# A change to a kernel

A Trainium2 kernel in Tile for eight cores. Each change is traced through the code before it is run; then its result is given, and at the end why.

## The inputs

From the reference program:

~~~python
kernel_name = 'mk_prb_d2_jaxref_r4_730af6'
~~~

The reference program's inputs, by name, type and shape, before any split over the cores:

~~~text
L0_attn_x: bfloat16 [1, 4096, 256]
L0_attn_W_q: bfloat16 [256, 256]
L0_attn_W_k: bfloat16 [256, 256]
L0_attn_W_v: bfloat16 [256, 256]
L0_attn_W_g: bfloat16 [256, 256]
L0_attn_W_o: bfloat16 [256, 256]
L0_attn_log_decay: bfloat16 [256]
L0_ffn_expert_sel: bfloat16 [16, 256]
L0_ffn_keys: bfloat16 [16, 256, 128]
L0_ffn_values: bfloat16 [16, 128, 256]
L1_attn_Wg: bfloat16 [4, 256, 256]
L1_attn_bg: bfloat16 [4, 256]
L1_attn_Wv: bfloat16 [4, 256, 256]
L1_attn_bv: bfloat16 [4, 256]
L1_attn_Wd: bfloat16 [4, 256, 256]
L1_attn_bd: bfloat16 [4, 256]
L1_attn_gate_W: bfloat16 [256, 4]
L1_ffn_gate_w: bfloat16 [8, 256]
L1_ffn_gate_b: bfloat16 [8]
L1_ffn_expert_bias: bfloat16 [8]
L1_ffn_w1: bfloat16 [8, 256, 1024]
L1_ffn_b1: bfloat16 [8, 1024]
L1_ffn_w2: bfloat16 [8, 1024, 256]
L1_ffn_b2: bfloat16 [8, 256]
~~~

## The kernel

This version passes the check below. Lines that stand in the diff are not repeated here, as marked.

~~~python
from contextlib import ExitStack
# ... lines 2 to 7 stand in the diff
I32 = mybir.dt.int32
A = mybir.AluOpType
ACT = mybir.ActivationFunctionType
AX = mybir.AxisListType
NT = 4
NB = 15
NS = NB * 64
GROUPS = [list(range(8))]
def input_shard_spec():
    return {"L0_attn_x": (None, ("core_a", "core_b", "hbm"), None)}
def kernel(tc, ins, outs):
    nc = tc.nc
    ins = {k: v[:] for k, v in ins.items()}
    out = outs[0]
    x_in = ins["L0_attn_x"]
    pid = nc.vector.partition_id()
    with ExitStack() as st:
        cp = st.enter_context(tc.sbuf_pool(name="const", bufs=1))
        wp = st.enter_context(tc.sbuf_pool(name="work", bufs=1))
        sp = st.enter_context(tc.sbuf_pool(name="stream", bufs=3))
        dp = st.enter_context(tc.tile_pool(name="dram", bufs=1, space=bass.MemoryType.DRAM))
        pm = st.enter_context(tc.psum_pool(name="pm", bufs=4))
        pa = st.enter_context(tc.psum_pool(name="pa", bufs=1))
        ps = st.enter_context(tc.psum_pool(name="ps", bufs=2))
        def sb(shape, dt, name, pool=wp, tag=None):
            return pool.tile(shape, dt, name=name, tag=tag or name)
        def mm(o, l, r, start, stop):
            return nc.tensor.matmul(o, l, r, start=start, stop=stop, skip_group_check=True)
        x = sb([128, NT, 256], BF, "x")
# ... lines 37 to 48 stand in the diff
        ld = sb([128, 1], BF, "ld", cp)
        nc.scalar.dma_start(out=ld[:], in_=ins["L0_attn_log_decay"][0:1].partition_broadcast(128))
        keys = sb([128, 16, 2, 128], BF, "keys", tag="T4a")
        for q in range(2):
# ... lines 53 to 106 stand in the diff
                self.xn = sb([128, NT, 256], BF, name + "xn")
                self.xT = sb([128, 2, 512], BF, name + "xT")
                self.mv = sb([128, NT, 2], F32, name + "mv")
                self.rs = sb([128, NT], F32, name + "rs")
            def stats(self, js):
                for j in js:
                    st6 = sp.tile([128, 6], F32, name="st6")
                    nc.vector.bn_stats(out=st6[:], in_=self.src[:, j])
                    nc.vector.bn_aggr(out=self.mv[:, j], in_=st6[:])
                s = slice(js[0], js[-1] + 1)
                nc.vector.tensor_scalar(out=self.rs[:, s], in0=self.mv[:, s, 1], scalar1=1e-5, scalar2=None, op0=A.add)
                nc.gpsimd.tensor_tensor(out=self.rs[:, s], in0=self.rs[:, s], in1=mhalf[:, s], op=A.pow)
            def norm(self, js, copy):
                for j in js:
                    nc.vector.tensor_scalar(out=self.xn[:, j], in0=self.src[:, j], scalar1=self.mv[:, j, 0:1], scalar2=self.rs[:, j:j + 1], op0=A.subtract, op1=A.mult)
                n = len(js)
                ptt = ps.tile([128, 2, n, 128], BF, name="pt")
                for i, j in enumerate(js):
                    for k in range(2):
                        nc.tensor.transpose(ptt[:, k, i], self.xn[:, j, k::2], ident[:])
                copy(out=self.xT[:, :, js[0] * 128:(js[-1] + 1) * 128], in_=ptt[:].rearrange("p k j t -> p k (j t)"))
        ln1 = LN(x, "a")
        for js in ((0, 1), (2, 3)):
            ln1.stats(js)
# ... lines 131 to 158 stand in the diff
            after_sel(nc.sync.dma_start(out=w1[:, e:e + 2], in_=ins["L1_ffn_w1"][e:e + 2].rearrange("e (p k) f -> p e k f", k=2)))
            after_sel(nc.sync.dma_start(out=w2[:, e:e + 2], in_=ins["L1_ffn_w2"][e:e + 2].rearrange("e (f p) d -> p e f d", p=128)))
        YT = sb([128, 2, 512], BF, "YT")
        gate = sb([128, 2, 512], BF, "gate")
        for o in range(2):
            p = pm.tile([128, 512], F32, name="mm")
            for k in range(2):
                mm(p[:], Msb[:, k, o::2], xT[:, k], start=(k == 0), stop=(k == 1))
            nc.scalar.copy(out=YT[:, o], in_=p[:])
        V = sb([128, NT, 256], BF, "V")
        for j2 in range(2):
            p = pm.tile([128, 2, 256], F32, name="mm")
            for j in range(2):
                for k in range(2):
                    jj = j2 * 2 + j
                    mm(p[:, j], xT[:, k, jj * 128:(jj + 1) * 128], wT["v"][:, k], start=(j == 0 and k == 0), stop=(j == 1 and k == 1))
            nc.vector.tensor_copy(out=V[:, j2 * 2:j2 * 2 + 2], in_=p[:])
        for o in range(2):
            p = pm.tile([128, 512], F32, name="mm")
            for k in range(2):
                mm(p[:], wT["g"][:, k, o * 128:(o + 1) * 128], xT[:, k], start=(k == 0), stop=(k == 1))
            nc.scalar.activation(out=gate[:, o], in_=p[:], func=ACT.Sigmoid)
        ST = sb([128, NT, 128], BF, "ST")
        p = pm.tile([128, NT, 128], F32, name="mm")
        for j in range(NT):
            for k in range(2):
                mm(p[:, j], xT[:, k, j * 128:(j + 1) * 128], YT[:, k, j * 128:(j + 1) * 128], start=(j == 0 and k == 0), stop=(j == NT - 1 and k == 1))
        nc.vector.tensor_tensor(out=ST[:], in0=p[:], in1=dmask[:].unsqueeze(1).broadcast_to([128, NT, 128]), op=A.mult)
        gO = sb([128, 2, 512], BF, "gO")
        for o in range(2):
            p = pm.tile([128, NT, 128], F32, name="mm")
            for j in range(NT):
# ... lines 191 to 230 stand in the diff
        ln2.norm((3,), nc.scalar.copy)
        xn2 = ln2.xn
        U = sb([128, 128], BF, "U", cp)
        nc.gpsimd.affine_select(out=U[:], in_=ones[:], pattern=[[1, 128]], compare_op=A.is_ge, fill=0.0, base=-1, channel_multiplier=-1)
        def iota(shape, dt, name, pattern, base, cm):
            t = sb(shape, dt, name, cp)
            nc.gpsimd.iota(t[:], pattern=pattern, base=base, channel_multiplier=cm, allow_small_or_imprecise_dtypes=True)
            return t
# ... lines 239 to 249 stand in the diff
            for k in range(2):
                mm(p[:, j, 0:8], xT2[:, k, j * 128:(j + 1) * 128], smT[:, k, 16:24], start=(j == 0 and k == 0), stop=False)
                mm(p[:, j, 8:12], xT2[:, k, j * 128:(j + 1) * 128], gW[:, k], start=False, stop=False)
            for i in range(2):
                mm(p[:, j, 0:8], ones[0:1, :], gb[:, i], start=False, stop=(j == NT - 1 and i == 1))
        nc.vector.tensor_copy(out=lg[:], in_=p[:])
        def top1(v, n, name):
            mx = sb([128, NT], F32, name + "mx")
            c = sb([128, NT, n], F32, name + "c")
            m2 = sb([128, NT], F32, name + "m2")
            hot = sb([128, NT, n], BF if n == 8 else F32, name + "h")
            def b(t):
                return t[:].unsqueeze(2).broadcast_to([128, NT, n])
            nc.vector.tensor_reduce(out=mx[:], in_=v, axis=AX.X, op=A.max)
            nc.vector.tensor_tensor(out=c[:], in0=v, in1=b(mx), op=A.is_equal)
            nc.vector.tensor_tensor(out=c[:], in0=c[:], in1=rev[:, 8 - n:8].unsqueeze(1).broadcast_to([128, NT, n]), op=A.mult)
            nc.vector.tensor_reduce(out=m2[:], in_=c[:], axis=AX.X, op=A.max)
            nc.vector.tensor_tensor(out=hot[:], in0=c[:], in1=b(m2), op=A.is_equal)
            return mx, hot
        _, oh = top1(lg[:, :, 0:8], 8, "oh")
        pr = pm.tile([128, NT + 1, 8], F32, name="mm")
        seq = []
        for j in range(NT):
            seq += [(j, ones, i) for i in range(j)] + [(j, U, j)]
        seq += [(NT, ones, i) for i in range(NT)]
        for n, (j, l, i) in enumerate(seq):
            mm(pr[:, j], l[:], oh[:, i], start=(n == 0), stop=(n == len(seq) - 1))
        rk = sb([128, NT + 1, 8], F32, "rk")
        nc.vector.tensor_copy(out=rk[:], in_=pr[:])
        ge = sb([128, 8, 7], F32, "ge")
        nc.vector.tensor_tensor(out=ge[:], in0=rk[:, NT].unsqueeze(2).broadcast_to([128, 8, 7]), in1=k64[:].unsqueeze(1).broadcast_to([128, 8, 7]), op=A.is_gt)
        ob = sb([128, 8], F32, "ob")
# ... lines 282 to 293 stand in the diff
        nc.vector.tensor_tensor(out=cst[:], in0=cst[:], in1=e64[:], op=A.subtract)
        def b8(t):
            return t[:].unsqueeze(1).broadcast_to([128, NT, 8])
        po = sb([128, NT, 8], F32, "po")
        nc.vector.scalar_tensor_tensor(out=po[:], in0=rk[:, 0:NT], scalar=64.0, in1=b8(cst), op0=A.is_ge, op1=A.mult)
        nc.vector.tensor_tensor(out=po[:], in0=po[:], in1=rk[:, 0:NT], op=A.add)
        nc.vector.tensor_tensor(out=po[:], in0=po[:], in1=b8(e64), op=A.add)
        nc.vector.tensor_tensor(out=po[:], in0=po[:], in1=oh[:], op=A.mult)
        pos = sb([128, NT], F32, "pos")
        nc.vector.tensor_reduce(out=pos[:], in_=po[:], axis=AX.X, op=A.add)
        pos16 = sb([128, NT], F16, "pos16")
        nc.vector.tensor_copy(out=pos16[:], in_=pos[:])
        P = []
        for j in range(NT):
# ... lines 308 to 327 stand in the diff
        nc.vector.scalar_tensor_tensor(out=g4b[:], in0=h1[:], scalar=-3e38, in1=g4, op0=A.mult, op1=A.add)
        t2, h2 = top1(g4b[:], 4, "g2")
        dlt = sb([128, NT], F32, "dlt")
        wA = sb([128, NT], F32, "wA")
        wB = sb([128, NT], F32, "wB")
        nc.vector.tensor_tensor(out=dlt[:], in0=t1[:], in1=t2[:], op=A.subtract)
        nc.scalar.activation(out=wA[:], in_=dlt[:], func=ACT.Sigmoid)
        nc.scalar.activation(out=wB[:], in_=dlt[:], func=ACT.Sigmoid, scale=-1.0)
        comb = sb([128, NT, 4], BF, "comb")
        nc.vector.tensor_tensor(out=h1[:], in0=h1[:], in1=wA[:].unsqueeze(2).broadcast_to([128, NT, 4]), op=A.mult)
        nc.vector.tensor_tensor(out=h2[:], in0=h2[:], in1=wB[:].unsqueeze(2).broadcast_to([128, NT, 4]), op=A.mult)
# ... lines 339 to 371 stand in the diff
            for k in range(2):
                p = pm.tile([128, 512], F32, name="mm")
                for j in range(NT):
                    mm(p[:, 0:hi - lo], xn2[:, j, k::2], P[j][:, lo:hi], start=(j == 0), stop=(j == NT - 1))
                (nc.scalar.copy if k else nc.vector.tensor_copy)(out=xg[k][:, lo:hi], in_=p[:, 0:hi - lo])
        ohT = sb([8, 512], BF, "ohT", tag="selT")
        pt = ps.tile([8, 512], BF, name="pt")
        for j in range(NT):
            nc.tensor.transpose(pt[:, j * 128:(j + 1) * 128], oh[:, j], ident[:])
        nc.vector.tensor_copy(out=ohT[:], in_=pt[:])
        pb = pm.tile([128, NT, 128], F32, name="mm")
        for j in range(NT):
            mm(pb[:, j], pos16[:, j:j + 1].broadcast_to([128, 128]), id16[:], start=(j == 0), stop=(j == NT - 1))
        posb = sb([128, 512], F16, "posb", tag="ST")
        nc.scalar.copy(out=posb[:], in_=pb[:].rearrange("p j t -> p (j t)"))
        PT = sb([128, 8, 512], BF, "PT", tag="T10")
        for s_ in range(8):
            nc.vector.tensor_scalar(out=PT[:, s_], in0=posb[:], scalar1=sidx[:, s_:s_ + 1], scalar2=None, op0=A.is_equal)
        combb = sb([128, 4, 512], BF, "combb", tag="r1")
        for m in range(4):
            p = pm.tile([128, NT, 128], F32, name="mm")
# ... lines 393 to 408 stand in the diff
            nc.scalar.activation(out=hT[:], in_=hb[:], func=ACT.Relu)
            return hT
        def down(s_, hts):
            py = ps.tile([128, 256], F32, name="pt")
            for f in range(8):
                for i, hT in enumerate(hts):
# ... lines 415 to 433 stand in the diff
            nc.vector.tensor_tensor(out=car[:, r + 1], in0=car[:, r], in1=rcv[:, r, 0:8], op=A.mult)
            nc.vector.tensor_tensor(out=car[:, r + 1], in0=car[:, r + 1], in1=rcv[:, r, 8:16], op=A.add)
        cin = sb([128, 8], F32, "cin")
        nc.vector.tensor_copy(out=cin[:], in_=car[:, bass.ds(pid, 1), :].rearrange("p a c -> p (a c)"))
        hw = sb([128, 8, 512], BF, "hw", tag="T11")
# ... lines 439 to 455 stand in the diff
~~~

## The check

Each version is built for the chip and then run in the instruction-level simulator with its race detector on. The run must end, and the outputs must be finite and agree with the reference within bounds. A version can fail by a data race, a semaphore race, a deadlock, NaN or inf, wrong values, a read of memory that it has not written, or a refusal by the build. The simulator fills memory that was never written with NaN and refuses most reads of bytes that still belong to an earlier tile. Tile gives a tile its slot at its first write; tiles of one tag take their slots in the order in which the code first writes them, while other ready work may be reordered; a deadlock over slots is found when the kernel is built.

## Change 1, to the kernel above

~~~diff
--- before.py
+++ after.py
@@ -2,6 +2,8 @@
 import concourse.bass as bass
 import concourse.tile as tile
 from concourse import mybir
+from concourse.libnrt import PhysicalAddress
+from concourse.replica_groups import get_dma_mask_from_physical, logical_to_physical_core_id
 BF = mybir.dt.bfloat16
 F32 = mybir.dt.float32
 F16 = mybir.dt.float16
@@ -37,12 +39,12 @@
         xr = x_in[0].rearrange("(j p) d -> p j d", p=128)
         nc.sync.dma_start(out=x[:, 0:2], in_=xr[:, 0:2])
         nc.scalar.dma_start(out=x[:, 2:4], in_=xr[:, 2:4])
+        W5 = sb([128, 5, 2, 256], BF, "W5", cp)
         w5 = {}
-        for n in ("g", "v", "q", "k", "o"):
-            t = sb([128, 2, 256], BF, "w_" + n, cp)
+        for i, n in enumerate(("q", "k", "g", "v", "o")):
             src = ins["L0_attn_W_" + n]
-            nc.sync.dma_start(out=t[:], in_=src.rearrange("(o p) d -> p o d", p=128) if n == "o" else src.rearrange("(p o) d -> p o d", o=2))
-            w5[n] = t
+            w5[n] = W5[:, i]
+            nc.sync.dma_start(out=w5[n], in_=src.rearrange("(o p) d -> p o d", p=128) if n == "o" else src.rearrange("(p o) d -> p o d", o=2))
         sm24 = sb([24, 256], BF, "sm24", cp)
         nc.scalar.dma_start(out=sm24[0:16, :], in_=ins["L0_ffn_expert_sel"])
         nc.scalar.dma_start(out=sm24[16:24, :], in_=ins["L1_ffn_gate_w"])
@@ -53,54 +55,14 @@
             nc.sync.dma_start(out=keys[:, q * 8:(q + 1) * 8], in_=ins["L0_ffn_keys"][q * 8:(q + 1) * 8].rearrange("e (p k) h -> p e k h", k=2))
         vals = sb([128, 16, 256], BF, "vals", tag="T4b")
         nc.sync.dma_start(out=vals[:], in_=ins["L0_ffn_values"].rearrange("e h v -> h e v"))
-        b24 = sb([24, 128], BF, "b24", cp)
-        for i, n in enumerate(("bg", "bv", "bd")):
-            nc.scalar.dma_start(out=b24[i * 8:(i + 1) * 8, :], in_=ins["L1_attn_" + n].rearrange("m (h p) -> (m h) p", p=128))
-        b1n = sb([64, 128], BF, "b1n", cp)
-        nc.scalar.dma_start(out=b1n[:], in_=ins["L1_ffn_b1"].rearrange("e (f p) -> (e f) p", p=128))
-        b2 = sb([8, 256], BF, "b2", cp)
-        nc.gpsimd.dma_start(out=b2[:], in_=ins["L1_ffn_b2"])
-        gW = sb([128, 2, 4], BF, "gW", cp)
-        nc.gpsimd.dma_start(out=gW[:], in_=ins["L1_attn_gate_W"].rearrange("(p k) m -> p k m", k=2))
-        gb = sb([1, 2, 8], BF, "gb", cp)
-        nc.gpsimd.dma_start(out=gb[:, 0], in_=ins["L1_ffn_gate_b"].unsqueeze(0))
-        nc.gpsimd.dma_start(out=gb[:, 1], in_=ins["L1_ffn_expert_bias"].unsqueeze(0))
         ones = sb([128, 128], BF, "ones", cp)
         nc.vector.memset(ones[:], 1.0)
+        mhalf = sb([128, NT], F32, "mhalf", cp)
+        nc.vector.memset(mhalf[:], -0.5)
+        warm = sb([128, 1], F32, "warm", cp)
+        nc.scalar.activation(out=warm[:], in_=mhalf[:, 0:1], func=ACT.Sigmoid)
         ident = sb([128, 128], BF, "ident", cp)
         nc.gpsimd.affine_select(out=ident[:], in_=ones[:], pattern=[[1, 128]], compare_op=A.is_equal, fill=0.0, base=0, channel_multiplier=-1)
-        m01 = sb([128, 128], BF, "m01", cp)
-        nc.gpsimd.affine_select(out=m01[:], in_=ones[:], pattern=[[1, 128]], compare_op=A.is_ge, fill=0.0, base=0, channel_multiplier=-1)
-        nc.gpsimd.affine_select(out=m01[:], in_=m01[:], pattern=[[-32, 4], [0, 32]], compare_op=A.is_ge, fill=0.0, base=0, channel_multiplier=1)
-        mhalf = sb([128, NT], F32, "mhalf", cp)
-        nc.vector.memset(mhalf[:], -0.5)
-        dec = sb([128, 1], F32, "dec", cp)
-        nc.scalar.activation(out=dec[:], in_=ld[:], func=ACT.Sigmoid)
-        dmask = sb([128, 128], F32, "dmask", cp)
-        dstep = sb([128, 128], F32, "dstep", cp)
-        nc.vector.tensor_scalar(out=dstep[:], in0=m01[:], scalar1=dec[:], scalar2=None, op0=A.mult)
-        nc.vector.tensor_tensor_scan(out=dmask[:], data0=dstep[:], data1=ident[:], initial=0.0, op0=A.mult, op1=A.add)
-        wT = {}
-        for n in ("g", "v", "o"):
-            t = sb([128, 2, 256], BF, "wT_" + n, cp)
-            pt = ps.tile([128, 2, 256], BF, name="pt")
-            for o in range(2):
-                for k in range(2):
-                    nc.tensor.transpose(pt[:, k, o * 128:(o + 1) * 128], w5[n][:, o, k::2], ident[:])
-            nc.scalar.copy(out=t[:], in_=pt[:])
-            wT[n] = t
-        smT = sb([128, 2, 24], BF, "smT", cp)
-        pt = ps.tile([128, 2, 24], BF, name="pt")
-        for k in range(2):
-            nc.tensor.transpose(pt[:, k], sm24[:, k::2], ident[0:24, 0:24])
-        nc.scalar.copy(out=smT[:], in_=pt[:])
-        bT = sb([128, 88], F32, "bT", cp)
-        Msb = sb([128, 2, 256], BF, "Msb", cp)
-        pM = pm.tile([128, 2, 256], F32, name="mm")
-        for d1 in range(2):
-            for o in range(2):
-                mm(pM[:, d1], w5["q"][:, o, d1::2], w5["k"][:, o], start=(d1 == 0 and o == 0), stop=(d1 == 1 and o == 1))
-        nc.scalar.copy(out=Msb[:], in_=pM[:])
         class LN:
             def __init__(self, src, name):
                 self.src = src
@@ -131,28 +93,72 @@
         ln1.norm((0, 1), nc.scalar.copy)
         ln1.norm((2, 3), nc.vector.tensor_copy)
         xT = ln1.xT
+        smT = sb([128, 2, 24], BF, "smT", cp)
+        pt = ps.tile([128, 2, 24], BF, name="pt")
+        for k in range(2):
+            nc.tensor.transpose(pt[:, k], sm24[:, k::2], ident[0:24, 0:24])
+        nc.scalar.copy(out=smT[:], in_=pt[:])
+        Msb = sb([128, 2, 256], BF, "Msb", cp)
+        pM = pm.tile([128, 2, 256], F32, name="mm")
+        for d1 in range(2):
+            for o in range(2):
+                mm(pM[:, d1], w5["q"][:, o, d1::2], w5["k"][:, o], start=(d1 == 0 and o == 0), stop=(d1 == 1 and o == 1))
+        nc.scalar.copy(out=Msb[:], in_=pM[:])
+        wT = {}
+        for n in ("v", "g", "o"):
+            t = sb([128, 2, 256], BF, "wT_" + n, cp)
+            pt = ps.tile([128, 2, 256], BF, name="pt")
+            for o in range(2):
+                for k in range(2):
+                    nc.tensor.transpose(pt[:, k, o * 128:(o + 1) * 128], w5[n][:, o, k::2], ident[:])
+            nc.scalar.copy(out=t[:], in_=pt[:])
+            wT[n] = t
+        m01 = sb([128, 128], BF, "m01", cp)
+        nc.gpsimd.affine_select(out=m01[:], in_=ones[:], pattern=[[1, 128]], compare_op=A.is_ge, fill=0.0, base=0, channel_multiplier=-1)
+        nc.gpsimd.affine_select(out=m01[:], in_=m01[:], pattern=[[-32, 4], [0, 32]], compare_op=A.is_ge, fill=0.0, base=0, channel_multiplier=1)
+        dec = sb([128, 1], F32, "dec", cp)
+        nc.scalar.activation(out=dec[:], in_=ld[:], func=ACT.Sigmoid)
+        dmask = sb([128, 128], F32, "dmask", cp)
+        dstep = sb([128, 128], F32, "dstep", cp)
+        nc.vector.tensor_scalar(out=dstep[:], in0=m01[:], scalar1=dec[:], scalar2=None, op0=A.mult)
+        nc.vector.tensor_tensor_scan(out=dmask[:], data0=dstep[:], data1=ident[:], initial=0.0, op0=A.mult, op1=A.add)
         r1 = sb([128, NT, 256], F32, "r1")
         for j in range(NT):
             nc.gpsimd.tensor_scalar(out=r1[:, j], in0=x[:, j], scalar1=ln1.mv[:, j, 0:1], scalar2=ln1.rs[:, j:j + 1], op0=A.subtract, op1=A.mult)
             nc.gpsimd.tensor_tensor(out=r1[:, j], in0=r1[:, j], in1=x[:, j], op=A.add)
+        b24 = sb([24, 128], BF, "b24", cp)
+        for i, n in enumerate(("bg", "bv", "bd")):
+            nc.gpsimd.dma_start(out=b24[i * 8:(i + 1) * 8, :], in_=ins["L1_attn_" + n].rearrange("m (h p) -> (m h) p", p=128))
+        b1n = sb([64, 128], BF, "b1n", cp)
+        nc.gpsimd.dma_start(out=b1n[:], in_=ins["L1_ffn_b1"].rearrange("e (f p) -> (e f) p", p=128))
+        b2 = sb([8, 256], BF, "b2", cp)
+        nc.gpsimd.dma_start(out=b2[:], in_=ins["L1_ffn_b2"])
+        gW = sb([128, 2, 4], BF, "gW", cp)
+        nc.gpsimd.dma_start(out=gW[:], in_=ins["L1_attn_gate_W"].rearrange("(p k) m -> p k m", k=2))
+        gb = sb([1, 2, 8], BF, "gb", cp)
+        nc.gpsimd.dma_start(out=gb[:, 0], in_=ins["L1_ffn_gate_b"].unsqueeze(0))
+        nc.gpsimd.dma_start(out=gb[:, 1], in_=ins["L1_ffn_expert_bias"].unsqueeze(0))
+        bT = sb([128, 88], F32, "bT", cp)
         selT = sb([16, 512], BF, "selT")
         p = pm.tile([128, 512], F32, name="mm")
         for k in range(2):
             mm(p[0:16, :], smT[:, k, 0:16], xT[:, k], start=(k == 0), stop=(k == 1))
         nc.scalar.activation(out=selT[:], in_=p[0:16, :], func=ACT.Sigmoid)
-        sel_d = dp.tile([16, 512], BF, name="sel_d")
-        nc.sync.dma_start(out=sel_d[:], in_=selT[:])
-        selb = [sb([128, 8, 512], BF, f"selb{i}", tag=f"T1{i}") for i in range(2)]
-        for q in range(4):
-            last_sel = nc.sync.dma_start(out=selb[q // 2][:, q % 2 * 4:q % 2 * 4 + 4], in_=sel_d[q * 4:(q + 1) * 4, :].flatten().partition_broadcast(128))
-        def after_sel(d):
-            tc.add_manual_dep(d.ins, last_sel.ins.name, mybir.DependencyInfo(mybir.DependencyClass.NoSync, mybir.DependencyReason.DATA), reason="queue order")
         wa = {}
         for n in ("Wg", "Wv", "Wd"):
             wa[n] = sb([128, 4, 2, 256], BF, "a" + n, cp)
-        for m2 in range(2):
-            for n in ("Wg", "Wv", "Wd"):
-                after_sel(nc.sync.dma_start(out=wa[n][:, m2 * 2:m2 * 2 + 2], in_=ins["L1_attn_" + n][m2 * 2:m2 * 2 + 2].rearrange("m (p k) e -> p m k e", k=2)))
+        def load_wa(m2):
+            return [nc.sync.dma_start(out=wa[n][:, m2 * 2:m2 * 2 + 2], in_=ins["L1_attn_" + n][m2 * 2:m2 * 2 + 2].rearrange("m (p k) e -> p m k e", k=2)) for n in ("Wg", "Wv", "Wd")]
+        load_wa(0)
+        selb = [sb([128, 8, 512], BF, f"selb{i}", tag=f"T1{i}") for i in range(2)]
+        sel_d = dp.tile([8, 512], BF, name="sel_d")
+        nc.sync.dma_start(out=sel_d[:], in_=selT[8:16, :])
+        for q in range(2):
+            last_sel = nc.sync.dma_start(out=selb[1][:, q * 4:q * 4 + 4], in_=sel_d[q * 4:(q + 1) * 4, :].flatten().partition_broadcast(128))
+        def after_sel(d):
+            tc.add_manual_dep(d.ins, last_sel.ins.name, mybir.DependencyInfo(mybir.DependencyClass.NoSync, mybir.DependencyReason.DATA), reason="queue order")
+        for d in load_wa(1):
+            after_sel(d)
         w1 = sb([128, 8, 2, 1024], BF, "w1", cp)
         w2 = sb([128, 8, 8, 256], BF, "w2", cp)
         for e in range(0, 8, 2):
@@ -191,40 +197,52 @@
                 mm(p[:, j], V[:, j, o * 128:(o + 1) * 128], ST[:, j], start=(j == 0), stop=(j == NT - 1))
             nc.vector.tensor_tensor(out=gO[:, o], in0=p[:].rearrange("p j t -> p (j t)"), in1=gate[:, o], op=A.mult)
         acc = [pa.tile([128, 2, 256], F32, name=f"acc{i}") for i in range(2)]
+        for e in range(8):
+            p = pm.tile([128, 512], F32, name="mm")
+            mm(p[:], ident[0:16, e:e + 1].broadcast_to([16, 128]), selT[:], start=True, stop=True)
+            nc.scalar.copy(out=selb[0][:, e], in_=p[:])
         scT = sb([128, 16, 512], BF, "scT", tag="T2")
-        for e in range(16):
-            p = pm.tile([128, 512], F32, name="mm")
-            for k in range(2):
-                mm(p[:], keys[:, e, k], xT[:, k], start=(k == 0), stop=(k == 1))
-            nc.vector.scalar_tensor_tensor(out=scT[:, e], in0=p[:], scalar=0.0, in1=selb[e // 8][:, e % 8], op0=A.max, op1=A.mult)
-            if e == 7:
-                for j in range(NT):
-                    for o in range(2):
-                        mm(acc[j // 2][:, j % 2], gO[:, o, j * 128:(j + 1) * 128], wT["o"][:, o], start=(j % 2 == 0 and o == 0), stop=False)
-                pt = ps.tile([128, 88], BF, name="pt")
-                nc.tensor.transpose(pt[:, 0:24], b24[:], ident[0:24, 0:24])
-                nc.tensor.transpose(pt[:, 24:88], b1n[:], ident[0:64, 0:64])
-                nc.scalar.copy(out=bT[:], in_=pt[:])
         x1 = sb([128, NT, 256], F32, "x1")
         ln2 = LN(x1, "b")
         xT2 = ln2.xT
-        def val(j, e):
-            mm(acc[j // 2][:, j % 2], scT[:, e, j * 128:(j + 1) * 128], vals[:, e], start=False, stop=(e == 15))
+        def scores(hf):
+            ts = slice(hf * 256, hf * 256 + 256)
+            for e2 in range(8):
+                p = pm.tile([128, 2, 256], F32, name="mm")
+                for i in range(2):
+                    for k in range(2):
+                        mm(p[:, i], keys[:, e2 * 2 + i, k], xT[:, k, ts], start=(i == 0 and k == 0), stop=(i == 1 and k == 1))
+                o = scT[:, e2 * 2:e2 * 2 + 2, ts]
+                sl = selb[e2 // 4][:, e2 % 4 * 2:e2 % 4 * 2 + 2, ts]
+                if e2 % 2:
+                    t = sp.tile([128, 2, 256], BF, name="hb")
+                    nc.scalar.activation(out=t[:], in_=p[:], func=ACT.Relu)
+                    nc.vector.tensor_tensor(out=o, in0=t[:], in1=sl, op=A.mult)
+                else:
+                    nc.vector.scalar_tensor_tensor(out=o, in0=p[:], scalar=0.0, in1=sl, op0=A.max, op1=A.mult)
+        def val(j):
+            for o in range(2):
+                mm(acc[j // 2][:, j % 2], gO[:, o, j * 128:(j + 1) * 128], wT["o"][:, o], start=(j % 2 == 0 and o == 0), stop=False)
+            for e in range(16):
+                mm(acc[j // 2][:, j % 2], scT[:, e, j * 128:(j + 1) * 128], vals[:, e], start=False, stop=(e == 15))
         def resid(j):
             nc.vector.tensor_tensor(out=x1[:, j], in0=acc[j // 2][:, j % 2], in1=r1[:, j], op=A.add)
-        for e in range(16):
-            for j in range(2):
-                val(j, e)
-        for j in range(2):
-            resid(j)
+        scores(0)
+        val(0)
+        val(1)
+        scores(1)
+        pt = ps.tile([128, 88], BF, name="pt")
+        nc.tensor.transpose(pt[:, 0:24], b24[:], ident[0:24, 0:24])
+        nc.tensor.transpose(pt[:, 24:88], b1n[:], ident[0:64, 0:64])
+        nc.scalar.copy(out=bT[:], in_=pt[:])
+        resid(0)
+        resid(1)
         ln2.stats((0, 1))
-        for e in range(16):
-            val(2, e)
+        val(2)
         ln2.norm((0, 1), nc.scalar.copy)
         resid(2)
         ln2.stats((2,))
-        for e in range(16):
-            val(3, e)
+        val(3)
         ln2.norm((2,), nc.scalar.copy)
         resid(3)
         ln2.stats((3,))
@@ -239,11 +257,19 @@
         iot = iota([128, NS], F16, "iot", [[1, NS]], 0, 0)
         k64 = iota([128, 7], F32, "k64", [[64, 7]], 64, 0)
         e64 = iota([128, 8], F32, "e64", [[64, 8]], 0, 0)
-        sidx = iota([128, 8], F32, "sidx", [[128, 8]], 0, 1)
-        bidx = iota([128, 7], F32, "bidx", [[1, 7]], 0, 0)
+        sidx = iota([128, 8], F32, "sidx", [[64, 8]], 0, 1)
+        nc.gpsimd.tensor_scalar(out=sidx[64:128], in0=sidx[64:128], scalar1=448.0, scalar2=None, op0=A.add)
+        bidx = iota([128, 8], F32, "bidx", [[1, 8]], 0, 0)
         rev = iota([128, 8], F32, "rev", [[-1, 8]], 8, 0)
         id16 = sb([128, 128], F16, "id16", cp)
         nc.gpsimd.tensor_copy(out=id16[:], in_=ident[:])
+        f8 = sb([64, 8], F32, "f8", cp)
+        nc.vector.tensor_reduce(out=f8[:], in_=ident[0:64, 0:64].rearrange("p (e f) -> p f e", e=8), axis=AX.X, op=A.add)
+        e8 = sb([64, 8], F32, "e8", cp)
+        nc.vector.tensor_reduce(out=e8[:], in_=ident[0:64, 0:64].rearrange("p (e f) -> p e f", e=8), axis=AX.X, op=A.add)
+        nc.vector.tensor_tensor(out=e8[:], in0=e8[:], in1=bidx[0:64], op=A.mult)
+        pdv = sb([64, 1], F32, "pdv", cp)
+        nc.vector.tensor_reduce(out=pdv[:], in_=e8[:], axis=AX.X, op=A.add)
         lg = sb([128, NT, 12], F32, "lg")
         p = pm.tile([128, NT, 12], F32, name="mm")
         for j in range(NT):
@@ -282,12 +308,12 @@
         nc.vector.tensor_reduce(out=ob[:], in_=ge[:], axis=AX.X, op=A.add)
         oi = sb([128, 8], F32, "oi")
         nc.vector.tensor_tensor_scan(out=oi[:], data0=ob[:], data1=ob[:], initial=0.0, op0=A.add, op1=A.bypass)
-        le = sb([1, 7, 8], F32, "le")
-        nc.vector.tensor_tensor(out=le[:], in0=oi[0:1].unsqueeze(1).broadcast_to([1, 7, 8]), in1=bidx[0:1].unsqueeze(2).broadcast_to([1, 7, 8]), op=A.is_le)
-        ef = sb([1, 7], F32, "ef")
+        le = sb([64, 7, 8], F32, "le")
+        nc.vector.tensor_tensor(out=le[:], in0=oi[0:64].unsqueeze(1).broadcast_to([64, 7, 8]), in1=bidx[0:64, 0:7].unsqueeze(2).broadcast_to([64, 7, 8]), op=A.is_le)
+        ef = sb([64, 7], F32, "ef")
         nc.vector.tensor_reduce(out=ef[:], in_=le[:], axis=AX.X, op=A.add)
         eidx = sb([1, 7], I32, "eidx")
-        nc.vector.tensor_scalar(out=eidx[:], in0=ef[:], scalar1=7.0, scalar2=None, op0=A.min)
+        nc.vector.tensor_scalar(out=eidx[:], in0=ef[0:1], scalar1=7.0, scalar2=None, op0=A.min)
         cst = sb([128, 8], F32, "cst")
         nc.vector.tensor_tensor(out=cst[:], in0=oi[:], in1=ob[:], op=A.subtract)
         nc.vector.tensor_scalar(out=cst[:], in0=cst[:], scalar1=64.0, scalar2=448.0, op0=A.mult, op1=A.add)
@@ -308,20 +334,26 @@
             t = sb([128, NS], BF, f"P{j}", tag=("YT", "gate", "V", "gO")[j])
             nc.vector.tensor_scalar(out=t[:], in0=iot[:], scalar1=pos[:, j:j + 1], scalar2=None, op0=A.is_equal)
             P.append(t)
-        bT2 = sb([128, 64], F32, "bT2", cp)
-        nc.gpsimd.tensor_copy(out=bT2[:], in_=bT[:, 24:88])
-        W = [(w1[:, e], w2[:, e], bT2[:, e * 8:e * 8 + 8]) for e in range(8)]
+        eh = sb([64, 7], F32, "eh")
+        nc.vector.tensor_scalar(out=eh[:], in0=ef[:], scalar1=pdv[:], scalar2=None, op0=A.is_equal)
+        bsel = sb([64, 7, 8], BF, "bsel")
+        nc.vector.tensor_tensor(out=bsel[:], in0=eh[:].unsqueeze(2).broadcast_to([64, 7, 8]), in1=f8[:].unsqueeze(1).broadcast_to([64, 7, 8]), op=A.mult)
+        pbs = pm.tile([128, 7, 8], F32, name="mm")
+        mm(pbs[:], b1n[:], bsel[:], start=True, stop=True)
+        ovb = sb([128, 7, 8], F32, "ovb")
+        nc.vector.tensor_copy(out=ovb[:], in_=pbs[:])
+        W = [None] * NB
+        for e in range(8):
+            W[2 * e] = (w1[:, e], w2[:, e], bT[:, 24 + e * 8:32 + e * 8], e * 64)
         stags = ["T4a", "T4b", "S0"]
         for b in range(7):
             rv = nc.sync.value_load(eidx[0:1, b:b + 1], min_val=0, max_val=7)
             sg = sb([128, 4096], BF, f"sg{b}", tag=stags[b % 3])
-            sb_ = sb([128, 8], F32, f"sgb{b}")
             a1 = sg[:, 0:2048].rearrange("p (k f) -> p k f", k=2)
             a2 = sg[:, 2048:4096].rearrange("p (f d) -> p f d", f=8)
-            nc.sync.dma_start(out=sb_[:], in_=bT2[:, bass.ds(rv * 8, 8)])
             nc.sync.dma_start(out=a1, in_=ins["L1_ffn_w1"][bass.ds(rv, 1)].rearrange("o (p k) f -> p (o k) f", k=2))
             nc.sync.dma_start(out=a2, in_=ins["L1_ffn_w2"][bass.ds(rv, 1)].rearrange("o (f p) d -> p (o f) d", p=128))
-            W.append((a1, a2, sb_[:]))
+            W[2 * b + 1] = (a1, a2, ovb[:, b], 512 + b * 64)
         g4 = lg[:, :, 8:12]
         t1, h1 = top1(g4, 4, "g1")
         g4b = sb([128, NT, 4], F32, "g4b")
@@ -339,33 +371,48 @@
         nc.vector.tensor_tensor(out=comb[:], in0=h1[:], in1=h2[:], op=A.add)
         hA = sb([128, 2, 8, 512], BF, "hA", tag="T2")
         hs, Ac = hA[:, 0], hA[:, 1]
-        for c in range(8):
+        SRC = (("Wg", ACT.Sigmoid), ("Wv", ACT.Tanh), ("Wd", ACT.Sigmoid))
+        Z = [None] * 8
+        def proj(c, lo, hi):
             m, h = c // 2, c % 2
-            z = {}
-            halves = ((0, 256), (256, 512)) if c == 0 else ((0, 512),)
-            pz = {n: pm.tile([128, 512], F32, name="mm") for n in ("Wg", "Wv", "Wd")}
-            for lo, hi in halves:
-                for n in ("Wg", "Wv", "Wd"):
-                    for k in range(2):
-                        mm(pz[n][:, lo:hi], wa[n][:, m, k, h * 128:(h + 1) * 128], xT2[:, k, lo:hi], start=(k == 0 and lo == 0), stop=(k == 1 and hi == 512))
-            for i, (n, f) in enumerate((("Wg", ACT.Sigmoid), ("Wv", ACT.Tanh), ("Wd", ACT.Sigmoid))):
-                t = sp.tile([128, 512], F32 if n == "Wd" else BF, name="z" + n)
-                nc.scalar.activation(out=t[:], in_=pz[n][:], func=f, bias=bT[:, i * 8 + c:i * 8 + c + 1])
-                z[n] = t
-            xs = sp.tile([128, 512], BF, name="xs")
-            nc.vector.tensor_tensor(out=xs[:], in0=z["Wg"][:], in1=z["Wv"][:], op=A.mult)
-            a = z["Wd"]
-            nc.gpsimd.tensor_scalar(out=a[:], in0=z["Wd"][:], scalar1=0.998, scalar2=0.001, op0=A.mult, op1=A.add)
+            if Z[c] is None:
+                Z[c] = [sp.tile([128, 512], F32 if n == "Wd" else BF, name="z" + n) for n, _ in SRC] + [sp.tile([128, 512], BF, name="xs")]
+            n_ = hi - lo
+            if n_ == 512:
+                pz = [pm.tile([128, 512], F32, name="mm")[:] for _ in SRC]
+            else:
+                pgv = pm.tile([128, 2, 256], F32, name="mm")
+                pd = pm.tile([128, 256], F32, name="mm")
+                pz = [pgv[:, 0], pgv[:, 1], pd[:]]
+            for i, (n, f) in enumerate(SRC):
+                packed = n_ < 512 and i < 2
+                for k in range(2):
+                    mm(pz[i], wa[n][:, m, k, h * 128:(h + 1) * 128], xT2[:, k, lo:hi], start=(k == 0 and not (packed and i == 1)), stop=(k == 1 and not (packed and i == 0)))
+            for i, (n, f) in enumerate(SRC):
+                nc.scalar.activation(out=Z[c][i][:, lo:hi], in_=pz[i], func=f, bias=bT[:, i * 8 + c:i * 8 + c + 1])
+            zg, zv, a, xs = (t[:, lo:hi] for t in Z[c])
+            nc.vector.tensor_tensor(out=xs, in0=zg, in1=zv, op=A.mult)
+            nc.gpsimd.tensor_scalar(out=a, in0=a, scalar1=0.998, scalar2=0.001, op0=A.mult, op1=A.add)
+        def scan(c):
+            a, xs = Z[c][2], Z[c][3]
             nc.vector.tensor_tensor_scan(out=hs[:, c], data0=a[:], data1=xs[:], initial=0.0, op0=A.mult, op1=A.add)
             nc.vector.tensor_tensor_scan(out=Ac[:, c], data0=a[:], data1=a[:], initial=1.0, op0=A.mult, op1=A.bypass)
+        for c in range(3):
+            proj(c, 0, 256)
+        for c in range(3):
+            proj(c, 256, 512)
+            scan(c)
+        for c in range(3, 8):
+            proj(c, 0, 512)
+            scan(c)
         snd = sb([128, 16], F32, "snd")
         rcv = sb([128, 8, 16], F32, "rcv")
         nc.vector.tensor_copy(out=snd[:, 0:8], in_=Ac[:, :, 511])
         nc.vector.tensor_copy(out=snd[:, 8:16], in_=hs[:, :, 511])
-        with tc.collective(replica_groups=GROUPS, shared_outs=[rcv[:]], sems=1) as cc:
-            (rs_,) = cc.sems
-            cc.remote_dma_broadcast_einops(rcv[:], snd[:], remote_sem=rs_, repeat="R p f -> S p R f")
-            cc.wait_inc(rs_, 16, acquire=[rcv[:]])
+        ev = [sb([128, 8, 256], BF, f"ev{j}", cp, tag=("aWg", "aWv", "aWd", "W5")[j]) for j in range(NT)]
+        cc = st.enter_context(tc.collective(replica_groups=GROUPS, shared_outs=[rcv[:]] + [t[:] for t in ev], sems=1 + NT))
+        cc.remote_dma_broadcast_einops(rcv[:], snd[:], remote_sem=cc.sems[0], repeat="R p f -> S p R f")
+        cc.wait_inc(cc.sems[0], 16, acquire=[rcv[:]])
         acc2 = [pa.tile([128, 2, 256], F32, name=f"acc{i}") for i in range(2)]
         xg = [sb([128, NS], BF, f"xg{k}", tag=("x", "axT")[k]) for k in range(2)]
         for lo, hi in ((0, 512), (512, NS)):
@@ -393,16 +440,14 @@
             for j in range(NT):
                 mm(p[:, j], comb[:, j, m:m + 1].broadcast_to([128, 128]), ident[:], start=(j == 0), stop=(j == NT - 1))
             nc.scalar.copy(out=combb[:, m], in_=p[:].rearrange("p j t -> p (j t)"))
-        for j in range(NT):
-            mm(acc2[j // 2][:, j % 2], ohT[:, j * 128:(j + 1) * 128], b2[:], start=(j % 2 == 0), stop=False)
         y = sb([128, 8, 256], BF, "y")
         nc.gpsimd.memset(y[64:128, 7], 0.0)
         def up(b):
-            a1, a2, bias = W[b]
+            a1, a2, bias, lo = W[b]
             ph = pm.tile([128, 8, 64], F32, name="mm")
             for f in range(8):
                 for k in range(2):
-                    mm(ph[:, f], a1[:, k, f * 128:(f + 1) * 128], xg[k][:, b * 64:(b + 1) * 64], start=(f == 0 and k == 0), stop=(f == 7 and k == 1))
+                    mm(ph[:, f], a1[:, k, f * 128:(f + 1) * 128], xg[k][:, lo:lo + 64], start=(f == 0 and k == 0), stop=(f == 7 and k == 1))
             hb = sp.tile([128, 8, 64], BF, name="hb")
             nc.vector.tensor_tensor(out=hb[:], in0=ph[:], in1=bias.unsqueeze(2).broadcast_to([128, 8, 64]), op=A.add)
             hT = sp.tile([128, 8, 64], BF, name="hT")
@@ -415,19 +460,13 @@
                     mm(py[i * 64:(i + 1) * 64], hT[:, f], W[s_ * 2 + i][1][:, f], start=(f == 0), stop=(f == 7))
             n = 64 * len(hts)
             (nc.vector.tensor_copy if s_ % 2 else nc.scalar.copy)(out=y[0:n, s_], in_=py[0:n])
-        def scatter(s_, js, stop):
-            for j in js:
-                mm(acc2[j // 2][:, j % 2], PT[:, s_, j * 128:(j + 1) * 128], y[:, s_], start=False, stop=stop and j % 2 == 1)
         prev = None
         for s_ in range(8):
             hts = [up(b) for b in range(s_ * 2, min(NB, s_ * 2 + 2))]
             if prev is not None:
                 down(s_ - 1, prev)
-            if s_ >= 2:
-                scatter(s_ - 2, range(NT), False)
             prev = hts
         down(7, prev)
-        scatter(6, range(NT), False)
         car = sb([128, 9, 8], F32, "car")
         nc.vector.memset(car[:, 0], 0.0)
         for r in range(7):
@@ -439,17 +478,28 @@
         for c in range(8):
             nc.vector.scalar_tensor_tensor(out=hw[:, c], in0=Ac[:, c], scalar=cin[:, c:c + 1], in1=hs[:, c], op0=A.mult, op1=A.add)
             nc.vector.tensor_tensor(out=hw[:, c], in0=hw[:, c], in1=combb[:, c // 2], op=A.mult)
-        for c in range(8):
-            for j in range(NT):
+        for j in range(NT):
+            ts = slice(j * 128, (j + 1) * 128)
+            o = acc2[j // 2][:, j % 2]
+            mm(o, ohT[:, ts], b2[:], start=(j % 2 == 0), stop=False)
+            for c in range(8):
                 h = c % 2
-                mm(acc2[j // 2][:, j % 2, h * 128:(h + 1) * 128], hw[:, c, j * 128:(j + 1) * 128], ident[:], start=False, stop=False)
-        scatter(7, range(NT), True)
-        mine = sb([128, NT, 256], BF, "mine", tag="axn")
-        for j in range(NT):
-            nc.vector.tensor_tensor(out=mine[:, j], in0=acc2[j // 2][:, j % 2], in1=x1[:, j], op=A.add)
-        every = sb([128, 8, NT * 256], BF, "every", tag="T2")
-        with tc.collective(replica_groups=GROUPS, shared_outs=[every[:]], sems=1) as cc:
-            (rs_,) = cc.sems
-            cc.remote_dma_broadcast_einops(every[:], mine[:].rearrange("p j d -> p (j d)"), remote_sem=rs_, repeat="R p f -> S p R f")
-            cc.wait_inc(rs_, 16, acquire=[every[:]])
-        nc.sync.dma_start(out=out[0].rearrange("(r j p) d -> p r j d", r=8, p=128), in_=every[:].rearrange("p r (j d) -> p r j d", j=NT))
+                mm(o[:, h * 128:(h + 1) * 128], hw[:, c, ts], ident[:], start=False, stop=False)
+            for s_ in range(8):
+                mm(o, PT[:, s_, ts], y[:, s_], start=False, stop=(s_ == 7 and j % 2 == 1))
+            nc.vector.tensor_tensor(out=ev[j][:, 0], in0=o, in1=x1[:, j], op=A.add)
+        outr = out[0].rearrange("(r j p) d -> j p r d", r=8, p=128)
+        for arm in tc.SwitchCoreId([mybir.EngineType.Pool, mybir.EngineType.SP]):
+            r = arm.logical % 8
+            first = arm.logical - r
+            phys = [logical_to_physical_core_id(first + q, arm.node_id_4) for q in range(8)]
+            masks = [get_dma_mask_from_physical(ph, phys[0]) for ph in phys]
+            if r:
+                pa_ = PhysicalAddress.from_phys(phys[0], node_id=arm.node_id_4)
+                for j in range(NT):
+                    cc.remote_dma(ev[j][:, r], ev[j][:, 0], remote_sem=cc.sems[1 + j], pid=pa_.pnc, routing_id=pa_.rid, dma_engine_mask=masks[r])
+            else:
+                for j in range(NT):
+                    cc.wait_inc(cc.sems[1 + j], sum(m.bit_count() for m in masks[1:]), acquire=[ev[j][:]])
+                for j in range(NT):
+                    nc.sync.dma_start(out=outr[j], in_=ev[j][:])
~~~

### Trace

1. Hunks in order:
   - Two imports for physical core ids.
   - `W5` [128,5,2,256] replaces five weight tiles.
   - Small loads move to the gpsimd queue. `mhalf` moves up and `warm` is added.
   - `smT`, `Msb`, `wT` and the mask move behind `ln1`.
   - `sel_d` shrinks to [8,512]. `load_wa` is split around the selector loads.
   - `selb[0]` now comes from matmuls. Scores run in token halves through `scores`, `val` and `resid`.
   - `sidx` is renumbered, `bidx` is widened, and `f8`, `e8`, `pdv` are new.
   - `le` and `ef` go to 64 partitions. `eh`, `bsel`, `ovb` replace `bT2` and the bias DMAs. `W` is interleaved.
   - `proj`/`scan` split the first three channels. `ev0..3` take tags aWg, aWv, aWd, W5. One collective holds 1+4 semaphores.
   - `acc2` is filled per j, and the all-gather becomes a gather to rank 0.

2. Moved reads. `LN.stats` reads `mhalf`, and `norm` reads `ident`; both are written before the class. `w5[n] = W5[:, i]` is a [128,2,256] view, so `w5[n][:, o, k::2]` and `w5["q"][:, o, d1::2]` keep their meaning. `b24`, `gW`, `gb`, `bT` are written before the transpose, the logits and `proj` read them. `warm` has an initialised input.

3. Are the selectors still right? `selT[8:16]` goes to `sel_d`, and q=0,1 fill `selb[1][:,0:8]` with rows 8..15. For e=0..7, `ident[0:16, e:e+1].broadcast_to([16, 128])` is a one-hot stationary operand, giving selT row e on all 128 partitions in one 2 KiB bank. In `scores`, e2=0 uses `selb[0][:,0:2]`, e2=3 uses `selb[0][:,6:8]`, e2=7 uses `selb[1][:,6:8]`. These match keys 2·e2 and 2·e2+1.

4. PSUM in `scores`: `p[:, i]` has i=0,k=0 as the only start in the bank. It clears the bank's bits, so i=1's first matmul overwrites, as the Trainium skill describes for groups on disjoint columns. `val(0)` starts the bank and `val(1)` does not, with columns 256..511 cleared. `val(3)` follows the read by `resid(2)` in the same bank; tile dependencies order those engines by bank. The `hb` tile is [128,2,256] bf16, 1024 B, equal to the later [128,8,64].

5. Slot numbering. W[2e] starts at 64e and W[2b+1] at 512+64b. `down` puts them on partitions 0..63 and 64..127 of `y[:, s_]`. `sidx` is 64·s+p, and upper partitions add 448: s=0,p=64 gives 512; s=3,p=64 gives 704=512+3·64; s=7,p=64 gives 960, which is past the last of 960 slots. The last half has no block, yet the matmul reads `y[64:128,7]`: `nc.gpsimd.memset(y[64:128, 7], 0.0)` writes it. The `pos` formula gives overflow at 512+64·excl+(rank−64), which agrees.

6. Overflow bias. `f8[p,f]` is 1 where p%8==f. `e8` is one-hot at p//8, and times `bidx[0:64]` (now 8 wide) sums to `pdv`=p//8. `eh` selects rows of expert ef[b]; `b1n`.T times `bsel` yields [128,7,8] in one bank. With ef=8 (unused block), `eh` is all zero and the bias is 0; its `xg` columns are zero and no token is scattered, so `eidx` clamped to 7 is harmless. `ef` holds on partitions 0..63 because `rk` comes from `ones`/`U` matmuls over all 128 outputs. All operands are legal vector forms with start partition 0.

7. Streamed weights: sg3 takes T4a from sg0. sg0 is last read by `down(0)`, emitted at s_=1; sg3 is first needed by `up(7)` at s_=3. Likewise sg6 needs `down(3)`, at s_=4, before s_=6. Four hT tiles over 3 slots: hT3's Relu waits for `down(0)`, which needs only hT0, hT1. No cycle.

8. In the half form, `pgv` holds Wg with start at k=0 and Wv without; Wv's bits were cleared by Wg's start, and k=1 then adds. `pd` has its own bank. Full form uses three of four "mm" slots. `scan` covers all 512 after both halves, so the carry is intact.

9. `acc2` per j: j=0 starts the bank, j=1 does not; `ohT`·`b2`, eight `hw` terms and eight scatter terms add. j=0 is read before any stop flag in its bank. The Trainium skill says the stop flag has no effect and that a synchronised read of a partial sum is allowed. j=1's first write then finds clear bits, because j=0's writes set only columns 0..255. `acc` was drained by `resid` earlier.

10. Gather. Could a peer write `ev` on rank 0 while `wa` or `W5` is still read? `ev` is in `shared_outs` of the collective opened after the last `proj`, and the broadcast, which precedes the gather, runs under it. How the entry publishes readiness lies inside the helper, not in the printed lines. Sizes: `ev` is 4096 B, against 4096 B for `wa` and 5120 B for `W5`.
    Rank r writes only slice r, r=1..7; slice 0 on rank 0 is local, so bytes are disjoint. Each semaphore serves one j, and `sum(m.bit_count() for m in masks[1:])` waits for all seven senders' engine increments, so no partial count satisfies it. The existing broadcast wait of 16 for eight peers means two per peer; whether each mask has two bits is not printed, but both sides use the same masks.

11. Output: `outr[j]` is [128,8,256], equal to `ev[j]`. Its DMA follows `wait_inc(..., acquire=[ev[j][:]])`, and slice 0 follows the vector add. Unwritten slices on ranks 1..7 are never read: they send `ev[j][:, 0]`. Only rank 0 writes `out`, where formerly every core did. The printed lines do not say whether other cores' outputs are compared; the arm is built consistently around a single writer.

12. Space: `every`, `mine`, `bT2` and the `sgb` tiles shared tags or disappear; `ev` reuses tags. Growth is a few hundred bytes. Tag reuse T10/T11, r1, ST, axT comes after `scores(1)`, `resid(3)` and the other last readers.

13. No fault was found. The riskiest access is the peers' write of `ev[j][:, r]` on rank 0, closed by `shared_outs=[rcv[:]] + [t[:] for t in ev]` and the full-count `wait_inc`. The remaining doubt is rank-0-only output and the helper's readiness rule. The forecast is a pass.

Verdict before the run: it passes the check (chance of passing: 70 in 100).

### Result

The version passed the check.

## Why change 1 passed

A near version read memory that it had not written, or went out of bounds:

~~~text
concourse.bass_interp.WorkerFailure: Worker process crashed during simulation: 2 (exit code 1), 3 (exit code 1), 4 (exit code 1), 5 (exit code 1), 6 (exit code 1), 7 (exit code 1), 8 (exit code 1)
Worker 2 raised RuntimeError: Attempt to read data for sbuf tensor ev0_1022 (id: 160) accessed memory that's potentially conflicting with
- aWg_249 (line 35, id: 41)
(The other workers' errors are in this exception's `raised`, and on stderr.)
~~~

From that version to this one:

~~~diff
--- before.py
+++ after.py
@@ -489,5 +489,6 @@
                 mm(o, PT[:, s_, ts], y[:, s_], start=False, stop=(s_ == 7 and j % 2 == 1))
             nc.vector.tensor_tensor(out=ev[j][:, 0], in0=o, in1=x1[:, j], op=A.add)
-        for arm in tc.SwitchCoreId([mybir.EngineType.Pool]):
+        outr = out[0].rearrange("(r j p) d -> j p r d", r=8, p=128)
+        for arm in tc.SwitchCoreId([mybir.EngineType.Pool, mybir.EngineType.SP]):
             r = arm.logical % 8
             first = arm.logical - r
@@ -501,5 +502,4 @@
                 for j in range(NT):
                     cc.wait_inc(cc.sems[1 + j], sum(m.bit_count() for m in masks[1:]), acquire=[ev[j][:]])
-        outr = out[0].rearrange("(r j p) d -> j p r d", r=8, p=128)
-        for j in range(NT):
-            nc.sync.dma_start(out=outr[j], in_=ev[j][:])
+                for j in range(NT):
+                    nc.sync.dma_start(out=outr[j], in_=ev[j][:])
~~~

The easiest place to break is the final store. Each `ev[j]` is [128, 8, 256], but a core writes only `ev[j][:, 0]`; slices 1 to 7 are filled only on the core with `r` equal to 0, by the peers' `cc.remote_dma(ev[j][:, r], ...)`.

The near version issued `nc.sync.dma_start(out=outr[j], in_=ev[j][:])` after the switch, so every core ran it. On the other cores slices 1 to 7 still held the bytes of the earlier tile of the tag. The message says so: a read of `ev0` conflicts with `aWg`, whose tag `ev0` takes. Workers 2 to 8 crashed and worker 1 is not listed, which fits one core owning all eight slices.

In this version the store stands in the `else` arm, behind `cc.wait_inc(..., acquire=[ev[j][:]])`, and SP joins `tc.SwitchCoreId` so that the DMA can be issued there. The wait itself holds no engine; it makes this core's later reads of `ev[j]` wait for the peers' count, and the store is such a read. The other arms read only `ev[j][:, 0]`, which the vector add wrote. The deciding rule, that most reads of bytes still belonging to an earlier tile are refused, this store's among them, comes from the stated check and the message.

On a chip. No chip run of this version is shown, and a pass in the simulator leaves that open.

The trace in hindsight. The forecast was right. Step 11 decided it: "Unwritten slices on ranks 1..7 are never read: they send `ev[j][:, 0]`", with the store behind the acquire. It did not single out the store's place in the arm as what makes this true; step 13 named the peers' write as the riskiest access instead.

Step 12 is wrong only in "Growth is a few hundred bytes", which counts the additions alone. Per partition and before padding, `warm`, `f8`, `e8`, `pdv`, `eh`, `bsel`, `ovb` and the wider `bidx` add 440 B, while `bT2` (256 B) and the seven `sgb` tiles (224 B) free 480 B. `W5` takes 5120 B for five tiles of 1024 B, and `le` and `ef` grow only in partitions, so the net change is close to zero.

Step 10 left the helper's readiness rule and the mask widths open, and step 11 the outputs of other cores; the pass shows only that none of them fails the check in the simulator.

To carry over. When an all-gather becomes a gather to one core, check that every whole-buffer read of the gathered tile moves into the arm of the core that receives, behind its acquire, since the other cores fill only their own slice.
